# A change to a kernel

A Trainium2 kernel in Tile. Each change is traced through the code before it is run; then its result is given, and at the end why.

## The inputs

The reference program's inputs, by name, type and shape:

~~~text
L0_attn_x: float32 [4, 2048, 256]
L0_attn_qkv_w: float32 [256, 768]
L0_attn_qkv_b: float32 [768]
L0_attn_out_w: float32 [256, 256]
L0_attn_out_b: float32 [256]
L0_ffn_gate_w: float32 [16, 256]
L0_ffn_gate_bias: float32 [16]
L0_ffn_w1: float32 [16, 192, 256]
L0_ffn_w2: float32 [16, 256, 192]
L0_ffn_w3: float32 [16, 192, 256]
L0_ffn_ws1: float32 [192, 256]
L0_ffn_ws2: float32 [256, 192]
L0_ffn_ws3: float32 [192, 256]
L0_c: float32 [4, 256]
L0_wmod: float32 [256, 1536]
~~~

## The kernel

This version passes the check below. Parts that the changes do not touch are left out, as marked.

~~~python
from contextlib import ExitStack
import concourse.bass as bass
import concourse.tile as tile
from concourse import mybir
from concourse.masks import make_causal_mask, make_identity
from concourse._compat import with_exitstack
F32 = mybir.dt.float32
FR = mybir.dt.float32r
BF = mybir.dt.bfloat16
U32 = mybir.dt.uint32
I32 = mybir.dt.int32
AF = mybir.ActivationFunctionType
ALU = mybir.AluOpType
AX = mybir.AxisListType
P = 128
B, T, D = 4, 2048, 256
H, HD = 16, 16
NG = 4
BT = 512
HB = BT // 2
NQ = T // BT
NB = B * NQ
E, I = 16, 192
EW = 2 * 2 * I + 2 * D
N = B * T
TT = 512
REG = N + TT
NT = (4 * N + E * (TT - 1)) // TT
ROW = D + 4 + 4 + 8
VG = 4 * (HD + 1) + 16
# ... lines 31 to 40 stand in the diff
        if len(self.queue) == 1:
# ... lines 42 to 63 stand in the diff
    ctx: ExitStack,
    tc: tile.TileContext,
    x: bass.AP,
    qkv_w: bass.AP,
    qkv_b: bass.AP,
    out_w: bass.AP,
    out_b: bass.AP,
    gate_w: bass.AP,
    gate_bias: bass.AP,
    w_all: bass.AP,
    c: bass.AP,
    wmod: bass.AP,
    rope: bass.AP,
    before: bass.AP,
    small: bass.AP,
    out: bass.AP,
):
    nc = tc.nc
    PSUM = bass.MemoryType.PSUM
    EN = mybir.EngineType
    const = ctx.enter_context(tc.tile_pool(name="const", bufs=1))
    dram = ctx.enter_context(tc.tile_pool(name="dram", bufs=1, space=bass.MemoryType.DRAM))
    ident = const.tile([P, P], F32, name="ident")
    make_identity(nc, ident)
    mhalf = const.tile([P, 4], F32, name="mhalf")
    nc.vector.memset(mhalf, -0.5)
    cT = const.tile([P, 2, B], F32, name="cT")
# ... lines 91 to 99 left out
    befb = const.tile([P, E, E], BF, name="befb")
    nc.vector.tensor_copy(befb, bef)
# ... lines 102 to 104 left out
    earlier = const.tile([P, P], BF, name="earlier")
    nc.gpsimd.memset(earlier, 1.0)
    nc.gpsimd.affine_select(
        out=earlier, in_=earlier, compare_op=ALU.is_gt, fill=0.0, base=0,
        pattern=[[1, P]], channel_multiplier=-1,
    )
    ones = const.tile([P, P], BF, name="ones")
    nc.vector.memset(ones, 1.0)
# ... lines 113 to 133 left out
    def gate(pool, g, name):
        sign = pool.tile(list(g.shape), F32, name=f"sign{name}")
        nc.vector.tensor_scalar(sign, g, 0.0, 2.0, ALU.is_ge, ALU.mult)
# ... lines 137 to 159 left out
                )
        nc.vector.tensor_copy(mod, pm)
        nc.vector.tensor_scalar_add(mod[:, 2:4, :], mod[:, 2:4, :], 1.0)
        rows = mw.tile([B, 4, D], F32, name="rows")
        for m in range(4):
            pr = mp.tile([B, D], F32, name=f"pr{m}")
            for k in range(2):
                nc.tensor.matmul(
                    pr,
                    lhsT=sg[:, k, :],
                    rhs=wm[:, k, (2 + m) * D : (3 + m) * D],
                    start=(k == 0),
                    stop=(k == 1),
                )
            nc.vector.tensor_copy(rows[:, m, :], pr)
        nc.vector.tensor_scalar_add(rows[:, 2, :], rows[:, 2, :], 1.0)
        gate(mw, rows[:, 0, :], "a")
        gate(mw, rows[:, 3, :], "b")
        rowd = dram.tile([B, 4 * D], F32, name="rowd")
        nc.sync.dma_start(rowd, rows.rearrange("b m d -> b (m d)"))
    x1d = [dram.tile([P, 4 * D], F32, name=f"x1d{n}") for n in range(NB)]
    hTd = [dram.tile([P, 2 * BT], F32, name=f"hTd{n}") for n in range(NB)]
    rowx = const.tile([P, NB, 4, 4], U32, name="rowx")
    run = const.tile([P, E], F32, name="run")
    nc.vector.tensor_copy(run, first)
    between = const.tile([1, 1], F32, name="between")
# ... lines 186 to 200 stand in the diff
        return xn
    def transposed(rows, to, pools, psum, tag, evict):
# ... lines 203 to 209 stand in the diff
                    pt[:, t * P : (t + 1) * P], rows[:, t, k * P : (k + 1) * P], ident
                )
            evict(hT[:, k, :], pt, k)
        return hT
# ... lines 214 to 224 stand in the diff
        nc.vector.tensor_add(prs[:, :, 3:5], sg[:, :, 0:2], sg[:, :, 2:4])
# ... lines 226 to 232 stand in the diff
            own = v.unsqueeze(3).to_broadcast(full)
# ... lines 234 to 256 stand in the diff
        rg = yield from ranks(gs, 4, None)
        am = tp.tile([P, 4, E], BF, tag="am", name="am")
        nc.vector.tensor_scalar(
            am.rearrange("p t (g e) -> p (t g) e", e=4),
            rg.rearrange("p t g -> p (t g)").unsqueeze(2).to_broadcast([P, 16, 4]),
            2.0,
# ... lines 263 to 291 stand in the diff
            nc.sync.dma_start(
# ... lines 293 to 313 stand in the diff
                nc.tensor.matmul(
                    lg[:, t, :],
                    lhsT=hT[:, k, t * P : (t + 1) * P],
                    rhs=gwT[:, k, :],
                    start=(k == 0),
# ... lines 319 to 341 stand in the diff
            sel,
            re.unsqueeze(2).to_broadcast(full),
            iota[:, :4].unsqueeze(1).unsqueeze(3).to_broadcast(full),
# ... lines 345 to 357 stand in the diff
                got = tp.tile([P, 4, 4], F32, tag="got", name="got", bufs=1)
                nc.vector.tensor_reduce(got, each, AX.X, ALU.add)
                nc.vector.tensor_copy(rowx[:, n], got)
            else:
                nc.vector.tensor_reduce(to, each, AX.X, ALU.add)
# ... lines 363 to 371 stand in the diff
                    in_=row[:, t, :],
                    in_offset=None,
                )
# ... lines 375 to 382 stand in the diff
    with ExitStack() as actx:
        acst = actx.enter_context(tc.tile_pool(name="acst", bufs=1))
        kvp = actx.enter_context(tc.tile_pool(name="kv", bufs=3))
        xp = actx.enter_context(tc.tile_pool(name="xa", bufs=1))
        tp = actx.enter_context(tc.tile_pool(name="ta", bufs=2))
        ep = actx.enter_context(tc.tile_pool(name="ea", bufs=4))
        psp = actx.enter_context(tc.tile_pool(name="ps", bufs=3, space=PSUM))
        pop = actx.enter_context(tc.tile_pool(name="po", bufs=1, space=PSUM))
        wps = actx.enter_context(tc.tile_pool(name="wps", bufs=1, space=PSUM))
        actx.enter_context(tc.manual_schedule(engines={EN.PE, EN.Activation, EN.DVE, EN.Pool}))
        idb = acst.tile([P, P], BF, name="idb")
        nc.vector.tensor_copy(idb, ident)
        mask = acst.tile([P, 4, P], BF, name="mask")
        make_causal_mask(nc, mask[:, 0, :], NEG)
        for t in range(1, 4):
            nc.vector.tensor_copy(mask[:, t, :], mask[:, 0, :])
        pick = acst.tile([P, P], FR, name="pick")
        nc.vector.memset(pick.bitcast(F32), 0.0)
        for j in range(4):
            nc.vector.memset(pick[32 * j : 32 * j + 2, :].bitcast(F32), 1.0)
        wqkv = acst.tile([P, 2, 3 * D], F32, name="wqkv")
        nc.sync.dma_start(wqkv, qkv_w.rearrange("(k p) n -> p k n", p=P))
        bqkv = acst.tile([P, 3 * D], F32, name="bqkv")
        nc.sync.dma_start(bqkv, qkv_b.partition_broadcast(P))
        wo = acst.tile([P, 2, D], F32, name="wo")
        nc.sync.dma_start(wo, out_w)
        ob = acst.tile([P, D], F32, name="ob")
        nc.sync.dma_start(ob, out_b.partition_broadcast(P))
        rp = acst.tile([P, T // P, 2, 2, HD // 2], F32, name="rp")
        nc.sync.dma_start(rp, rope)
        mparts, mbs = [], []
        for n in range(2):
            t_ = acst.tile([P, 4, 4, 2 + NQ], F32, name=f"mparts{n}")
            nc.gpsimd.memset(t_, NEG)
            mparts.append(t_)
            t_ = acst.tile([P, 4, P], FR, name=f"mb{n}")
            nc.gpsimd.memset(t_.bitcast(F32), 0.0)
            mbs.append(t_)
        va_new = acst.tile([P, NG, 4, VG], F32, name="va")
        vh = va_new[:, :, :, : 4 * (HD + 1)].rearrange("p g t (h e) -> p g t h e", e=HD + 1)
        nc.gpsimd.memset(va_new, 0.0)
        for g in range(NG):
# ... lines 425 to 437 stand in the diff
                    pt,
                    AF.Identity,
                    bias=mod[:, k, b : b + 1],
                    scale=mod[:, 2 + k, b : b + 1],
                )
            hT = yield from transposed(xn, "hT", tp, wps, "w", evict)
            rest = None
            def lower(cols, whole, high, low):
                nc.gpsimd.tensor_tensor(
                    low[:, :, cols], whole, high[:, :, cols].bitcast(F32), ALU.subtract
                )
            def store(half, high, low):
                for c_ in range(4):
                    to = (qd, kd)[c_ // 2][n].rearrange("(h part d) t -> part h d t", part=4, d=HD)
                    to = to[:, 8 * (c_ % 2) : 8 * (c_ % 2) + 8]
                    for part in range(4):
                        of = (high, low, *((high, low) if c_ < 2 else (low, high)))[part]
                        nc.sync.dma_start(
                            to[part][:, :, half * HB : (half + 1) * HB], of[:, c_, :].bitcast(F32)
# ... lines 457 to 463 stand in the diff
                        pq, lhsT=lT[k], rhs=wqkv[:, k, : 2 * D], start=(k == 0), stop=(k == 1)
# ... lines 465 to 476 stand in the diff
                        pv, lhsT=lT[k], rhs=wqkv[:, k, 2 * D :], start=(k == 0), stop=(k == 1)
                    )
                nc.vector.tensor_add(
                    vh[:, :, t, :, 1:],
                    pv.rearrange("p (g h e) -> p g h e", g=NG, e=HD),
                    bqkv[:, 2 * D :].rearrange("p (g h e) -> p g h e", g=NG, e=HD),
                )
                parts = qk.rearrange("p (h e two) -> p h e two", e=HD // 2, two=2)
# ... lines 485 to 491 stand in the diff
                        parts[:, :, :, s].unsqueeze(2).to_broadcast(full),
                        rp[:, qb * 4 + t, s].unsqueeze(1).to_broadcast(full),
                        ALU.mult,
# ... lines 495 to 504 stand in the diff
                        pt[:, c_, :],
                        xr[:, 8 * c_ : 8 * c_ + 8, :].rearrange("p h d -> p (h d)"),
                        ident,
                    )
                if t % 2 == 0:
                    high = tp.tile([P, 4, HB], FR, tag="high", name="high", bufs=1)
                    low = tp.tile([P, 4, HB], FR, tag="low", name="low", bufs=1)
                cols = slice(t % 2 * P, (t % 2 + 1) * P)
                nc.scalar.copy(high[:, :, cols], pt)
# ... lines 514 to 522 stand in the diff
        units = [[(n, g)] for n in range(NQ) for g in range(NG)]
        for n in range(NQ, NB, NQ):
            for pair in ((1, 2), (0, 3)):
                units += [[(n + k, g) for k in pair] for g in range(NG)]
        def pairs(rows, g):
            return rows[2 * g * P : (2 * g + 2) * P, :].rearrange("(q p) t -> p q t", p=P)
        def load(u):
            qt = kvp.tile([P, 2, 2, BT], FR, tag="qt", name="qt")
            for k, (n, g) in enumerate(units[u]):
                nc.sync.dma_start(qt[:, k].bitcast(F32), pairs(qd[n], g))
                qts[n, g] = qt[:, k]
            b, qb = divmod(n, NQ)
            kt = kvp.tile([P, 2, T], FR, tag="kt", name="kt")
            va = kvp.tile([P, T // P, VG], F32, tag="vg", name="vg")
            for kb in range(qb + 1):
                m = b * NQ + kb
                nc.sync.dma_start(
                    kt[:, :, kb * BT : (kb + 1) * BT].bitcast(F32), pairs(kd[m], g)
                )
                nc.sync.dma_start(va[:, 4 * kb : 4 * kb + 4, :], vd[m][:, g])
            for n, g in units[u]:
                kts[n, g], vas[n, g] = kt, va
        mts, turns = {}, []
        def row_max(n, g):
            qb = n % NQ
            qt, kt = qts[n, g], kts[n, g]
            turn_ = len(turns) % 2
            turns.append((n, g))
            parts = mparts[turn_]
            for q in range(2):
                def scores(ps, t, key, width, to, start=True, stop=True):
                    for half in range(2):
                        rows = slice(64 * half, 64 * half + 64)
                        nc.tensor.matmul(
                            ps[:, half, to : to + width],
                            lhsT=qt[rows, q, t * P : (t + 1) * P],
                            rhs=kt[rows, q, key : key + width],
                            start=start,
                            stop=stop,
                            skip_group_check=True,
                        )
                def best(ps, to, width):
                    nc.vector.tensor_reduce(to, ps[:, :, :width], AX.X, ALU.max)
# ... lines 566 to 576 stand in the diff
                        ps[:, half, :],
                        lhsT=idb,
                        rhs=mask.rearrange("p t k -> p (t k)"),
                        start=True,
                        stop=False,
                        skip_group_check=True,
                    )
                for t in range(4):
                    scores(ps, t, qb * BT + t * P, P, t * P, start=False, stop=(t == 3))
                nc.vector.tensor_reduce(
                    mine[:, :, :, 0],
                    ps.rearrange("p h (t k) -> p h t k", k=P),
                    AX.X,
# ... lines 590 to 600 stand in the diff
                parts[:, :, :, : 2 + qb],
                AX.X,
                ALU.max,
# ... lines 604 to 616 stand in the diff
            mt = tp.tile([P, BT], FR, tag="mt", name="mt", bufs=3)
            nc.scalar.copy(mt, pm)
            mts[n, g] = mt
        def max_pieces(unit):
# ... lines 621 to 627 stand in the diff
                atoks[n] = tp.tile([P, 4, D], F32, tag="atok", name="atok")
            pt = wps.tile([P, 4, P], F32, tag="w", name="pot")
            for t in range(4):
                nc.tensor.transpose(pt[:, t, :], osb[:, t * P : (t + 1) * P], ident)
            each = pt.rearrange("p t (j e) -> p t j e", e=32)
            rl = tp.tile([P, 4, 4], F32, tag="rl", name="rl")
            nc.vector.reciprocal(rl, each[:, :, :, 0])
            nc.vector.tensor_tensor(
                atoks[n][:, :, 64 * g : 64 * g + 64].rearrange("p t (j e) -> p t j e", e=HD),
                each[:, :, :, 1 : HD + 1],
                rl.unsqueeze(3).to_broadcast([P, 4, 4, HD]),
                ALU.mult,
            )
            if g == NG - 1:
                ends.add(finish(n))
# ... lines 643 to 653 stand in the diff
                    wog, wo, garow.unsqueeze(1).to_broadcast([P, 2, D]), ALU.mult
                )
                obg = tp.tile([P, D], F32, tag="obg", name="obg", bufs=1)
                nc.gpsimd.tensor_tensor(obg, ob, garow, ALU.mult)
                gates["rows"] = (wog, obg)
# ... lines 659 to 677 stand in the diff
                    for k in range(2):
                        nc.tensor.matmul(
                            ps[:, t, :],
                            lhsT=aT[:, k, at : at + P],
                            rhs=wog[:, k, :],
                            start=(k == 0),
                            stop=(k == 1),
                        )
# ... lines 686 to 693 stand in the diff
        ahead.pulled = 0
        load(0)
        load(1)
        maxes.add(row_max(*units[0][0]))
        maxes.drain()
        after_max.drain()
        for n in range(1, NQ):
            ahead.add(prologue(n))
        for n in range(NQ, NB, NQ):
            for k in (1, 2, 0, 3):
                ahead.add(prologue(n + k))
        need, starts = [], [0]
        order = [n for n in range(1, NQ)]
        order += [n + k for n in range(NQ, NB, NQ) for k in (1, 2, 0, 3)]
        for u, unit in enumerate(units):
            b, qb = divmod(unit[-1][0], NQ)
            blocks = [b * NQ + k for k in range(qb + 1)]
            need.append(max([order.index(n) + 1 for n in blocks if n] + [0]))
            starts.append(starts[-1] + sum(4 * (n % NQ + 1) for n, g in unit))
        marks = [(0, 0)]
        for u in range(len(units)):
            step = starts[u - 1] - (starts[u - 1] - starts[u - 2]) // 3 if u > 1 else 0
            if need[u] > marks[-1][1]:
                marks.append((step, need[u]))
        def due(at):
            for (a0, v0), (a1, v1) in zip(marks, marks[1:]):
                if at <= a1:
                    return int(-(-PIECES * (v0 + (v1 - v0) * (at - a0) / (a1 - a0)) // 1))
            return PIECES * marks[-1][1]
        def weigh(step):
            n, g, k_, nkt, off, es, va = step
            if k_ == 0:
                pos_[0] = pop.tile([P, BT], F32, tag="po", name="po")
            po = pos_[0]
            for j in range(4):
                nc.tensor.matmul(
                    po[32 * j : 32 * j + 32, off:],
                    lhsT=va[:, k_, j * (HD + 1) : j * (HD + 1) + 32],
                    rhs=es[j // 2][:, j % 2, off:],
                    start=(k_ == 0),
                    stop=(k_ == nkt - 1),
                )
            if k_ == nkt - 1:
                osb = tp.tile([P, BT], F32, tag="osb", name="osb", bufs=1)
# ... lines 738 to 744 stand in the diff
            for n, g in unit:
                first_ = 4 * (n % NQ)
                steps_ += [
                    (n, g, k_, first_ + 4, max(0, k_ - first_) * P) for k_ in range(first_ + 4)
                ]
            share = [2.0 - st_[4] / BT for st_ in steps_[: len(steps_) - 2]]
            left = 0
            if u + 1 < len(units):
                left = max_pieces(units[u + 1])
                for n, g in units[u + 1]:
                    maxes.add(row_max(n, g))
            drawn = 0
# ... lines 757 to 764 stand in the diff
                        after_max.pull(1)
                    qt, kt, va, mt = (of.pop((n, g)) for of in (qts, kts, vas, mts))
                if s_ == len(steps_) - len(steps_) // 3 and u + 2 < len(units):
                    ahead.pull(need[u + 2] * PIECES - ahead.pulled)
                    load(u + 2)
                es = [ep.tile([P, 2, BT], F32, tag="e", name="e") for q in range(2)]
                sts = [psp.tile([P, 2, BT], F32, tag="s", name="st") for q in range(2)]
                for q in range(2):
                    for h_ in range(2):
                        rows = slice(64 * h_ + 32 * q, 64 * h_ + 32 * q + 32)
                        nc.tensor.matmul(
                            sts[q][:, h_, off:], lhsT=pick[rows, :], rhs=mt[rows, off:],
                            start=True, stop=False,
                        )
                for q in range(2):
                    for h_ in range(2):
                        rows = slice(64 * h_, 64 * h_ + 64)
                        nc.tensor.matmul(
                            sts[q][:, h_, off:],
                            lhsT=kt[rows, q, k_ * P : (k_ + 1) * P],
                            rhs=qt[rows, q, off:],
                            start=False,
                            stop=True,
                        )
                for q in range(2):
                    nc.scalar.activation(
                        es[q][:, :, off:], sts[q][:, :, off:], AF.Exp, scale=SCALE
                    )
                    if k_ >= nkt - 4:
                        nc.gpsimd.affine_select(
                            out=es[q][:, :, off : off + P],
                            in_=es[q][:, :, off : off + P],
                            compare_op=ALU.is_ge,
                            fill=0.0,
                            base=0,
                            pattern=[[0, 2], [1, P]],
                            channel_multiplier=-1,
                        )
                draw(sum(share[:s_]) + (share[s_] / 2 if s_ < len(share) else 0))
                if held is not None:
                    weigh(held)
# ... lines 806 to 821 stand in the diff
            rest.drain()
    wp = ctx.enter_context(tc.tile_pool(name="wexp", bufs=4))
    xp = ctx.enter_context(tc.tile_pool(name="xm", bufs=3))
    tp = ctx.enter_context(tc.tile_pool(name="tm", bufs=2))
    hp = ctx.enter_context(tc.tile_pool(name="hm", bufs=3))
    gup = ctx.enter_context(tc.tile_pool(name="gu", bufs=4, space=PSUM))
    yps = ctx.enter_context(tc.tile_pool(name="yps", bufs=1, space=PSUM))
    tps = ctx.enter_context(tc.tile_pool(name="tps", bufs=1, space=PSUM))
    def small_tile(name, shape):
        return tp.tile(shape, F32, name=name, bufs=1)
    nrow = small_tile("nrow", [P, E])
    nc.vector.tensor_sub(nrow, run, first)
    more = small_tile("more", [P, E, E])
    nc.vector.tensor_tensor(
        more,
        nrow.unsqueeze(2).to_broadcast([P, E, E]),
        steps.unsqueeze(1).to_broadcast([P, E, E]),
        ALU.is_gt,
    )
    ntile = small_tile("ntile", [P, E])
    nc.vector.tensor_reduce(ntile, more, AX.X, ALU.add)
    nc.vector.tensor_mul(more, bef, ntile.unsqueeze(1).to_broadcast([P, E, E]))
    upto = small_tile("upto", [P, E])
    nc.vector.tensor_reduce(upto, more, AX.X, ALU.add)
    nc.vector.tensor_add(upto, upto, ntile)
    shift = small_tile("shift", [P, E])
    nc.vector.scalar_tensor_tensor(shift, upto, float(TT), run, ALU.mult, ALU.subtract)
    last = small_tile("last", [P, 1])
    nc.vector.tensor_scalar_add(last, upto[:, E - 1 : E], -1.0)
    at = small_tile("at", [P, 1])
    nc.vector.tensor_tensor(at, last, iota_p, ALU.min)
    past = small_tile("past", [P, E])
    nc.vector.tensor_scalar(past, upto, at, None, ALU.is_le)
    tab = small_tile("tab", [P, 3])
    nc.vector.tensor_reduce(tab[:, 0:1], past, AX.X, ALU.add)
# ... lines 857 to 859 left out
    nc.vector.tensor_scalar(into, shift, -1.0, None, ALU.mult)
    nc.vector.tensor_mul(into, into, mine)
    nc.vector.tensor_reduce(tab[:, 1:2], into, AX.X, ALU.add)
    nc.vector.scalar_tensor_tensor(tab[:, 1:2], at, float(TT), tab[:, 1:2], ALU.mult, ALU.add)
    real = small_tile("real", [P, 1])
    nc.vector.tensor_tensor(real, last, iota_p, ALU.is_ge)
    nc.vector.tensor_scalar(tab[:, 2:3], tab[:, 0:1], 5.0, real, ALU.add, ALU.mult)
# ... lines 867 to 886 left out
    def load(i):
# ... lines 888 to 896 left out
        issued.append(d_)
# ... lines 898 to 923 left out
    def silu_mul(to, g, u):
        nc.scalar.activation(to, g, AF.Sigmoid)
        nc.vector.tensor_mul(to, to, g)
        nc.vector.tensor_mul(to, to, u)
# ... lines 928 to 932 left out
    def inner_b(wt, xT):
        gu = gate_up(wt, xT, 2 * P)
        hb = hp.tile([P, TT // 2], F32, tag="hb", name="hb")
        for half in range(2):
            cols = slice(half * TT // 2, (half + 1) * TT // 2)
            silu_mul(hb[64 * half : 64 * half + 64, :], gu[:64, cols], gu[64:, cols])
        return hb
    def outer(wt, ha, hb):
        pss = [yps.tile([P, 2, D], F32, tag=f"y{half}", name=f"y{half}") for half in range(2)]
        for half in range(2):
            for t in range(2):
                at_ = (2 * half + t) * P
                nc.tensor.matmul(
# ... lines 946 to 950 left out
                    skip_group_check=True,
                )
        for t in range(2):
            for half in range(2):
                rows = slice(64 * half, 64 * half + 64)
                nc.tensor.matmul(
# ... lines 957 to 961 left out
                    skip_group_check=True,
                )
        return pss
    def give(i, ha, hb):
        xt = xts.pop(i)
        full = [P, TT // P, 4]
        picked = []
        for k, of in enumerate(
            (xt[:, :, D + 4 : D + 8], iota[:, 1:5].unsqueeze(1).to_broadcast(full))
        ):
            each = tp.tile(full, F32, tag=f"is{k}", name=f"is{k}")
            nc.vector.scalar_tensor_tensor(
                each, xt[:, :, D : D + 4], whose[:, i : i + 1], of, ALU.is_equal, ALU.mult
            )
            got = tp.tile([P, TT // P], F32, tag=f"of{k}", name=f"of{k}")
            nc.vector.tensor_reduce(got, each, AX.X, ALU.add)
            picked.append(got)
        w, slot = picked
        to = tp.tile([P, TT // P], U32, tag="to", name="to")
# ... lines 981 to 985 left out
        nc.vector.scalar_tensor_tensor(there, slot, 0.0, there, ALU.is_gt, ALU.mult)
        nc.vector.scalar_tensor_tensor(to, there, float(i * TT), aside, ALU.add, ALU.add)
        yt = hp.tile([P, TT // P, D], F32, tag="yt", name="yt")
        pss = outer(wts_[i], ha, hb)
        for t in range(TT // P):
# ... lines 991 to 993 left out
            else:
                nc.vector.tensor_scalar(yt[:, t, :], ps, w[:, t : t + 1], None, ALU.mult)
        for t in range(TT // P):
            s_ = nc.gpsimd.indirect_dma_start(
                out=yd[:, :],
                out_offset=bass.IndirectOffsetOnAxis(ap=to[:, t : t + 1], axis=0),
# ... lines 1000 to 1006 left out
    held = None
    with tc.manual_schedule(engines={EN.PE}):
        turn(0)
        for i in range(NT + 1):
# ... lines 1011 to 1014 left out
            if held is not None:
# ... lines 1016 to 1024 left out
    for n in range(NB):
# ... lines 1026 to 1028 left out
        hT = xp.tile([P, 2, BT], F32, tag="hTs", name="hTs")
# ... lines 1030 to 1033 left out
        nc.sync.dma_start(
            yg.rearrange("p t j d -> p t (j d)"),
            yd[4 * n * BT : 4 * (n + 1) * BT, :].rearrange("(t p j) d -> p t (j d)", p=P, j=4),
# ... lines 1037 to 1041 left out
        nc.gpsimd.tensor_tensor(acc, yg[:, :, 0], yg[:, :, 1], ALU.add)
        for half in range(2):
            rows = slice(2 * half, 2 * half + 2)
            nc.vector.tensor_add(acc[:, rows], acc[:, rows], pss[half])
        nc.vector.tensor_mul(acc, acc, gb.unsqueeze(1).to_broadcast([P, 4, D]))
        nc.gpsimd.tensor_tensor(acc, acc, xb, ALU.add)
        nc.sync.dma_start(out[n * BT : (n + 1) * BT, :].rearrange("(t p) d -> p t d", p=P), acc)
def _rope():
    import numpy as np
    inv = np.float32(1.0) / np.float32(10000.0) ** (
        np.arange(0, HD, 2, dtype=np.float32) / np.float32(HD)
# ... lines 1053 to 1057 left out
    return np.ascontiguousarray(tab.reshape(T // P, P, 2, 2, HD // 2).transpose(1, 0, 2, 3, 4))
def kernel(**inputs):
# ... lines 1060 to 1073 left out
    experts.append(packed(*(v[f"ffn_ws{i}"] for i in (1, 3, 2))))
    before = np.tril(np.ones((E, E), np.float32), -1)
# ... lines 1076 to 1094 left out
    args = [
        nc.dram_tensor(k, a.shape, mybir.dt.from_np(a.dtype), kind="ExternalInput").ap()
        for k, a in arrays.items()
    ]
    args.append(nc.dram_tensor("out", (B * T, D), F32, kind="ExternalOutput").ap())
# ... lines 1100 to 1103 left out
~~~

## The check

Each version is built for the chip and then run in the instruction-level simulator with its race detector on. The run must end, and the outputs must be finite and agree with the reference within bounds. A version can fail by a data race, a semaphore race, a deadlock, NaN or inf, wrong values, a read of memory that it has not written, or a refusal by the build. The simulator fills memory that was never written with NaN and refuses most reads of bytes that still belong to an earlier tile. Tile gives a tile its slot at its first write; tiles of one tag take their slots in the order in which the code first writes them, while other ready work may be reordered; a deadlock over slots is found when the kernel is built.

## Change 1, to the kernel above

~~~diff
--- before.py
+++ after.py
@@ -31,10 +31,26 @@
 SCALE = HD**-0.5
 EPS = 1e-5
 NEG = -1e30
+class Budget:
+    def __init__(self):
+        self.bank, self.vector, self.pool = 1, 0.0, 0.0
+    def step(self, vector, pool):
+        self.bank = 1
+        self.vector = min(self.vector + vector, 2.0)
+        self.pool = min(self.pool + pool, 2.5)
+    def has(self, need):
+        bank, vector, pool = need
+        return bank <= self.bank and (not vector or self.vector > 0) and (not pool or self.pool > 0)
+    def take(self, need):
+        bank, vector, pool = need
+        self.bank -= bank
+        self.vector -= vector
+        self.pool -= pool
 class Background:
-    def __init__(self):
+    def __init__(self, budget):
         self.queue = []
-        self.bank = 0
+        self.budget = budget
+        self.need = (0, 0, 0)
         self.pulled = 0
     def add(self, gen):
         self.queue.append(gen)
@@ -42,22 +58,23 @@
             self.ready()
     def ready(self):
         if self.queue:
-            self.bank = next(self.queue[0])
-    def pull(self, n=1, banks=99):
-        used = 0
-        while n > 0 and self.queue and used + self.bank <= banks:
-            used += self.bank
+            self.need = next(self.queue[0])
+    def pull(self, n=1):
+        while n > 0 and self.queue:
+            self.budget.take(self.need)
             n -= 1
             self.pulled += 1
             try:
-                self.bank = next(self.queue[0])
+                self.need = next(self.queue[0])
             except StopIteration:
                 self.queue.pop(0)
-                self.bank = 0
                 self.ready()
-        return used
-    def drain(self, to=0):
-        while len(self.queue) > to:
+    def fill(self, n=99):
+        while n > 0 and self.queue and self.budget.has(self.need):
+            self.pull(1)
+            n -= 1
+    def drain(self):
+        while self.queue:
             self.pull(1)
 @with_exitstack
 def adaln_attention_moe(
@@ -186,15 +203,18 @@
     def normalise(xb, pools, xn):
         mv = pools.tile([P, 4, 2], F32, tag="mv", name="mv")
         for t in range(4):
+            yield 0, 0.6, 0
             st = pools.tile([P, 6], F32, tag="bst", name="bst")
             nc.vector.bn_stats(st, xb[:, t, :])
             nc.vector.bn_aggr(mv[:, t, :], st)
-        yield 0
+        yield 0, 0.2, 1.0
         rs = pools.tile([P, 4], F32, tag="rs", name="rs")
         nc.vector.tensor_scalar_add(rs, mv[:, :, 1], EPS)
         nc.gpsimd.tensor_tensor(rs, rs, mhalf, ALU.pow)
-        yield 0
+        yield 0, 0, 0
         for t in range(4):
+            if t % 2 == 0:
+                yield 0, 0.9, 0
             nc.vector.tensor_scalar(
                 xn[:, t, :], xb[:, t, :], mv[:, t, 0:1], rs[:, t : t + 1], ALU.subtract, ALU.mult
             )
@@ -203,7 +223,7 @@
         hT = pools.tile([P, 2, BT], F32, tag=to, name=to, bufs=1)
         for k in range(2):
             if k:
-                yield 1
+                yield 1, 0, 0
             pt = psum.tile([P, BT], F32, tag=tag, name="pt")
             for t in range(4):
                 nc.tensor.transpose(
@@ -214,11 +234,12 @@
     def route(lg, tp):
         sc = tp.tile([P, 4, E], F32, tag="sc", name="sc")
         nc.scalar.activation(sc, lg, AF.Exp, scale=-1.0)
-        yield 0
+        yield 0, 0.6, 0
         nc.vector.tensor_scalar_add(sc, sc, 1.0)
         nc.vector.reciprocal(sc, sc)
         sb = tp.tile([P, 4, E], F32, tag="sb", name="sb")
         nc.vector.tensor_add(sb, sc, gbias.unsqueeze(1).to_broadcast([P, 4, E]))
+        yield 0, 0.9, 0
         sg = sb.rearrange("p t (g e) -> p (t g) e", e=4)
         prs = tp.tile([P, 16, 6], F32, tag="prs", name="prs", bufs=1)
         nc.vector.tensor_add(prs[:, :, 0:3], sg[:, :, 0:3], sg[:, :, 1:4])
@@ -226,7 +247,7 @@
         nc.vector.tensor_add(prs[:, :, 5:6], sg[:, :, 0:1], sg[:, :, 3:4])
         gs = tp.tile([P, 4, 4], F32, tag="gs", name="gs")
         nc.vector.tensor_reduce(gs.rearrange("p t g -> p (t g)"), prs, AX.X, ALU.max)
-        yield 0
+        yield 0, 0.8, 0
         def ranks(v, k, allowed):
             full = [P, 4, k, k]
             other = v.unsqueeze(2).to_broadcast(full)
@@ -234,23 +255,21 @@
             eng = nc.gpsimd if k == E else nc.vector
             gt = tp.tile(full, BF, tag=f"gt{k}", name=f"gt{k}", bufs=1)
             nc.vector.tensor_tensor(gt, other, own, ALU.is_gt)
+            if k == E:
+                yield 0, 1.2, 0
             eq = tp.tile(full, BF, tag=f"eq{k}", name=f"eq{k}", bufs=1)
             nc.vector.tensor_tensor(eq, other, own, ALU.is_equal)
-            if k == E:
-                yield 0
-            eng.tensor_tensor(
-                eq, eq, befb[:, :k, :k].unsqueeze(1).to_broadcast(full), ALU.mult
-            )
-            if k == E:
-                yield 0
-            eng.tensor_tensor(gt, gt, eq, ALU.add)
-            if k == E:
-                yield 0
+            with_ = befb[:, :k, :k].unsqueeze(1).to_broadcast(full)
+            todo = [(eq, eq, with_, ALU.mult), (gt, gt, eq, ALU.add)]
             if allowed is not None:
-                eng.tensor_tensor(gt, gt, allowed.unsqueeze(2).to_broadcast(full), ALU.mult)
-            if k == E:
-                yield 0
-                yield 0
+                todo.append((gt, gt, allowed.unsqueeze(2).to_broadcast(full), ALU.mult))
+            for out, in0, in1, op in todo:
+                for t in (slice(0, 2), slice(2, 4)) if k == E else (slice(0, 4),):
+                    if k == E:
+                        yield 0, 0, 1.1
+                    eng.tensor_tensor(out[:, t], in0[:, t], in1[:, t], op)
+            yield 0, 0, 0
+            yield 0, 1.2 if k == E else 0.6, 0
             rk = tp.tile([P, 4, k], F32, tag=f"rk{k}", name=f"rk{k}")
             nc.vector.tensor_reduce(rk, gt, AX.X, ALU.add)
             return rk
@@ -263,29 +282,27 @@
             None,
             ALU.is_lt,
         )
-        yield 0
+        yield 0, 1.2, 0
         re = yield from ranks(sb, E, am)
-        yield 0
+        yield 0, 0.7, 0
         ch = tp.tile([P, 4, E], F32, tag="ch", name="ch")
         nc.vector.scalar_tensor_tensor(ch, re, 4.0, am, ALU.is_lt, ALU.mult)
         w = tp.tile([P, 4, E], F32, tag="w", name="w")
         nc.vector.tensor_mul(w, ch, sc)
         den = tp.tile([P, 4], F32, tag="den", name="den")
         nc.vector.tensor_reduce(den, w, AX.X, ALU.add)
+        yield 0, 0.9, 0
         nc.vector.tensor_scalar_add(den, den, 1e-20)
         nc.vector.reciprocal(den, den)
         nc.vector.tensor_mul(w, w, den.unsqueeze(2).to_broadcast([P, 4, E]))
         nc.vector.tensor_scalar_mul(w, w, 2.5)
-        yield 0
         return re, ch, w
     modbs = [None, None]
     def send(n, xp, tp, psum, tag):
-        yield 0
+        yield 0, 0, 0
         row = xp.tile([P, 4, ROW], F32, tag="xs", name="row")
         xb = row[:, :, :D]
         nc.sync.dma_start(xb, x1d[n].rearrange("p (t d) -> p t d", d=D))
-        for _ in range(3):
-            yield 0
         if modbs[1] != n // NQ:
             modbs[1] = n // NQ
             modb = tp.tile([P, 2, D], F32, tag="modb", name="modb", bufs=1)
@@ -293,21 +310,23 @@
                 modb.rearrange("p m d -> p (m d)"), rowd[n // NQ, D : 3 * D].partition_broadcast(P)
             )
             modbs[0] = modb
+        for _ in range(3):
+            yield 0, 0, 0
         h = yield from normalise(xb, tp, xb)
-        yield 0
         for m, op in ((1, ALU.mult), (0, ALU.add)):
             for t in (slice(0, 2), slice(2, 4)):
+                yield 0, 0, 1.3
                 nc.gpsimd.tensor_tensor(
                     h[:, t], h[:, t], modbs[0][:, m, :].unsqueeze(1).to_broadcast([P, 2, D]), op
                 )
-                yield 0
-        yield 1
+        yield 0, 0, 0
+        yield 1, 0, 0
         def evict(to, pt, k):
             nc.scalar.copy(to, pt)
         hT = yield from transposed(h, "hT2", tp, psum, tag, evict)
         nc.sync.dma_start(hTd[n], hT.rearrange("p k t -> p (k t)"))
-        yield 0
-        yield 1
+        yield 0, 0, 0
+        yield 1, 0, 0
         lg = psum.tile([P, 4, E], F32, tag=tag, name="lg")
         for t in range(4):
             for k in range(2):
@@ -319,23 +338,31 @@
                     stop=(k == 1),
                 )
         re, ch, w = yield from route(lg, tp)
+        yield 0, 0.2, 0
         chb = tp.tile([P, 4, E], BF, tag="chb", name="chb")
         nc.vector.tensor_copy(chb, ch)
-        yield 0
-        yield 1
-        pk = psum.tile([P, 2, 4, E], F32, tag=tag, name="pk")
-        for k, m in enumerate((earlier, ones)):
-            nc.tensor.matmul(
-                pk[:, k].rearrange("p t e -> p (t e)"),
-                lhsT=m,
-                rhs=chb.rearrange("p t e -> p (t e)"),
-                start=True,
-                stop=True,
-            )
+        yield 0, 0, 0
+        yield 1, 0.5, 0
+        pk = psum.tile([P, 5, E], F32, tag=tag, name="pk")
+        flat = chb.rearrange("p t e -> p (t e)")
+        to = pk.rearrange("p t e -> p (t e)")
+        nc.tensor.matmul(
+            to[:, : 4 * E], lhsT=earlier, rhs=flat, start=True, stop=False, skip_group_check=True
+        )
+        for t in range(1, 5):
+            for at, width in (((t, 5 - t),) if t < 4 else ((4, 1),)):
+                nc.tensor.matmul(
+                    to[:, at * E : (at + width) * E],
+                    lhsT=ones,
+                    rhs=flat[:, : width * E],
+                    start=False,
+                    stop=(t == 4),
+                    skip_group_check=True,
+                )
         pos = tp.tile([P, 4, E], F32, tag="pos", name="pos")
-        for t in range(4):
-            nc.vector.tensor_add(pos[:, t, :], pk[:, 0, t, :], run)
-            nc.vector.tensor_add(run, run, pk[:, 1, t, :])
+        nc.vector.tensor_add(pos, pk[:, :4, :], run.unsqueeze(1).to_broadcast([P, 4, E]))
+        nc.vector.tensor_add(run, run, pk[:, 4, :])
+        yield 0, 0.9, 0
         full = [P, 4, 4, E]
         sel = tp.tile(full, F32, tag="sel", name="sel", bufs=1)
         nc.vector.tensor_tensor(
@@ -345,13 +372,13 @@
             ALU.is_equal,
         )
         nc.vector.tensor_mul(sel, sel, ch.unsqueeze(2).to_broadcast(full))
-        yield 0
         iotas = iota.unsqueeze(1).unsqueeze(2).to_broadcast(full)
         for of, to in (
             (pos.unsqueeze(2).to_broadcast(full), None),
             (w.unsqueeze(2).to_broadcast(full), row[:, :, D + 4 : D + 8]),
             (iotas, row[:, :, D : D + 4]),
         ):
+            yield 0, 1.0, 0
             each = tp.tile(full, F32, tag="each", name="each", bufs=1)
             nc.vector.tensor_mul(each, sel, of)
             if to is None:
@@ -363,9 +390,10 @@
         nc.vector.tensor_scalar_add(
             row[:, :, D + 8 :], four.unsqueeze(2).to_broadcast([P, 4, 8]), 4.0 * n * BT
         )
-        yield 0
+        yield 0, 0, 0
         for t in range(4):
             for j in range(4):
+                yield 0, 0, 1.1
                 s_ = nc.gpsimd.indirect_dma_start(
                     out=xs[:, :],
                     out_offset=bass.IndirectOffsetOnAxis(ap=rowx[:, n, t, j : j + 1], axis=0),
@@ -375,8 +403,6 @@
                 tc.declare_no_dep(s_.ins, group="rows", reason="rows are distinct")
                 tc.add_to_no_dep_group("rows", s_.ins)
                 nc.gpsimd.memset(between, 0.0)
-                if (t, j) != (3, 3):
-                    yield 0
     qd = [dram.tile([2 * NG * P, BT], F32, name=f"qd{n}") for n in range(NB)]
     kd = [dram.tile([2 * NG * P, BT], F32, name=f"kd{n}") for n in range(NB)]
     vd = [dram.tile([P, NG, 4, VG], F32, name=f"vd{n}") for n in range(NB)]
@@ -425,13 +451,13 @@
             nc.gpsimd.memset(vh[:, g, :, :, 0:1], 1.0)
         def prologue(n):
             b, qb = divmod(n, NQ)
-            yield 0
+            yield 0, 0, 0
             xb = xp.tile([P, 4, D], F32, tag="xp", name="xb")
             nc.sync.dma_start(xb, x[n * BT : (n + 1) * BT, :].rearrange("(t p) d -> p t d", p=P))
             for _ in range(3):
-                yield 0
+                yield 0, 0, 0
             xn = yield from normalise(xb, tp, xb)
-            yield 1
+            yield 1, 0, 0
             def evict(to, pt, k):
                 nc.scalar.activation(
                     to,
@@ -457,7 +483,7 @@
                         )
             for t in range(4):
                 lT = [hT[:, k, t * P : (t + 1) * P] for k in range(2)]
-                yield 1
+                yield 1, 0.7, 0
                 pq = wps.tile([P, BT], F32, tag="w", name="pq")
                 for k in range(2):
                     nc.tensor.matmul(
@@ -465,12 +491,12 @@
                     )
                 qk = tp.tile([P, 2 * D], F32, tag="qk", name="qk", bufs=1)
                 nc.vector.tensor_add(qk, pq, bqkv[:, : 2 * D])
-                yield 0
+                yield 0, 0, 1.3 if rest is not None else 0
                 if rest is not None:
                     lower(*rest)
                     if t == 2:
                         store(0, *rest[2:])
-                yield 1
+                yield 1, 0.4, 0
                 pv = wps.tile([P, D], F32, tag="w", name="pv")
                 for k in range(2):
                     nc.tensor.matmul(
@@ -485,7 +511,7 @@
                 full = [P, 2 * H, 2, HD // 2]
                 prod = []
                 for s in range(2):
-                    yield 0
+                    yield 0, 0, 1.3
                     r_ = tp.tile(full, F32, tag=f"r{s}", name=f"r{s}", bufs=1)
                     nc.gpsimd.tensor_tensor(
                         r_,
@@ -495,10 +521,10 @@
                     )
                     prod.append(r_.rearrange("p h a e -> p h (a e)"))
                 xr = prod[0]
-                yield 0
+                yield 0, 0, 1.3
                 nc.gpsimd.tensor_tensor(xr, xr, prod[1], ALU.add)
-                yield 0
-                yield 1
+                yield 0, 0, 0
+                yield 1, 0, 0
                 pt = wps.tile([P, 4, P], F32, tag="w", name="ptq")
                 for c_ in range(4):
                     nc.tensor.transpose(
@@ -514,9 +540,9 @@
                 whole = tp.tile([P, 4, P], F32, tag="whole", name="whole", bufs=1)
                 nc.scalar.copy(whole, pt)
                 rest = (cols, whole, high, low)
-            yield 0
+            yield 0, 0, 1.3
             lower(*rest)
-            yield 0
+            yield 0, 0, 0
             store(1, *rest[2:])
             nc.sync.dma_start(vd[n], va_new)
         qts, kts, vas = {}, {}, {}
@@ -566,11 +592,11 @@
                 mine = parts[:, 2 * q : 2 * q + 2]
                 for kb in range(qb):
                     for t in range(4):
-                        yield 0
+                        yield 0, 1.15, 0
                         ps = psp.tile([P, 2, BT], F32, tag="s", name="ps")
                         scores(ps, t, kb * BT, BT, 0)
                         best(ps, mine[:, :, t, 2 + kb], BT)
-                yield 0
+                yield 0, 1.15, 0
                 ps = psp.tile([P, 2, BT], F32, tag="s", name="ps")
                 for half in range(2):
                     nc.tensor.matmul(
@@ -590,11 +616,11 @@
                     ALU.max,
                 )
                 for t in range(1, 4):
-                    yield 0
+                    yield 0, 0.15 + 0.27 * t, 0
                     ps = psp.tile([P, 2, BT], F32, tag="s", name="ps")
                     scores(ps, t, qb * BT, t * P, 0)
                     best(ps, mine[:, :, t, 1], t * P)
-            yield 0
+            yield 0, 0.8, 0
             negm = tp.tile([P, 2, 2, 4], F32, tag="negm", name="negm")
             nc.vector.tensor_reduce(
                 negm.rearrange("p q h t -> p (q h) t"),
@@ -604,13 +630,12 @@
                 negate=True,
             )
             mb = mbs[turn_].rearrange("p t (h q e) -> p q h t e", h=2, q=2)
-            for q in range(2):
-                nc.vector.tensor_copy(mb[:, q, :, :, 0], negm[:, q])
-                nc.vector.tensor_sub(mb[:, q, :, :, 1], negm[:, q], mb[:, q, :, :, 0].bitcast(F32))
+            nc.vector.tensor_copy(mb[:, :, :, :, 0], negm)
+            nc.vector.tensor_sub(mb[:, :, :, :, 1], negm, mb[:, :, :, :, 0].bitcast(F32))
             after_max.add(max_rows(n, g, mbs[turn_]))
         def max_rows(n, g, mb):
-            yield 0
-            yield 1
+            yield 0, 0, 0
+            yield 1, 0, 0
             pm = wps.tile([P, BT], F32, tag="w", name="pmx")
             for t in range(4):
                 nc.tensor.transpose(pm[:, t * P : (t + 1) * P], mb[:, t, :].bitcast(F32), ident)
@@ -621,7 +646,7 @@
             return sum(8 * (n % NQ + 1) + 1 for n, g in unit)
         atoks = {}
         def divided(n, g, osb):
-            yield 1
+            yield 1, 0.7, 0
             if g == 0:
                 while len(atoks) > 1:
                     ends.pull(1)
@@ -643,11 +668,10 @@
         gates = {}
         def finish(n):
             b = n // NQ
-            yield 0
+            yield 0, 0, 0
             if gates.get("batch") != b:
                 gates["batch"] = b
-                garow = tp.tile([P, 2 * H, 2, HD // 2], F32, tag="r1", name="garow", bufs=1)
-                garow = garow.rearrange("p h a e -> p (h a e)")[:, :D]
+                garow = tp.tile([P, D], F32, tag="garow", name="garow", bufs=1)
                 nc.sync.dma_start(garow, rowd[b, :D].partition_broadcast(P))
                 wog = tp.tile([P, 2, D], F32, tag="wog", name="wog", bufs=1)
                 nc.gpsimd.tensor_tensor(
@@ -659,19 +683,19 @@
             wog, obg = gates["rows"]
             xb = xp.tile([P, 4, D], F32, tag="xf", name="xb")
             nc.sync.dma_start(xb, x[n * BT : (n + 1) * BT, :].rearrange("(t p) d -> p t d", p=P))
-            yield 1
+            yield 1, 0, 0
             def evict(to, pt, k):
                 nc.scalar.copy(to, pt)
             aT = yield from transposed(atoks[n], "aT", tp, wps, "w", evict)
             atoks.pop(n)
             halves = (slice(0, 2), slice(2, 4))
             for t in halves:
-                yield 0
+                yield 0, 0, 1.3
                 nc.gpsimd.tensor_tensor(
                     xb[:, t], xb[:, t], obg.unsqueeze(1).to_broadcast([P, 2, D]), ALU.add
                 )
             for t2 in range(2):
-                yield 1
+                yield 1, 0.7, 0
                 ps = wps.tile([P, 2, D], F32, tag="w", name="pj")
                 for t in range(2):
                     at = (2 * t2 + t) * P
@@ -686,8 +710,8 @@
                 nc.vector.tensor_add(xb[:, halves[t2]], xb[:, halves[t2]], ps)
             nc.sync.dma_start(x1d[n], xb.rearrange("p t d -> p (t d)"))
             after.add(send(n, xp, tp, wps, "w"))
-        ahead, maxes, after_max = Background(), Background(), Background()
-        over, ends, after = Background(), Background(), Background()
+        budget = Budget()
+        ahead, maxes, after_max, over, ends, after = (Background(budget) for _ in range(6))
         ahead.add(prologue(0))
         ahead.drain()
         PIECES = ahead.pulled
@@ -738,7 +762,7 @@
                 nc.scalar.copy(osb, po)
                 over.add(divided(n, g, osb))
         pos_ = [None]
-        at = owed = 0
+        at = 0
         held = None
         for u, unit in enumerate(units):
             steps_ = []
@@ -757,8 +781,9 @@
             def draw(upto):
                 nonlocal drawn
                 want = min(left, -(-left * upto // sum(share)))
-                maxes.pull(int(want - drawn))
-                drawn = max(drawn, int(want))
+                n = min(int(want - drawn), 1 if want - drawn < 3 else 2)
+                maxes.pull(n)
+                drawn += n
             for s_, (n, g, k_, nkt, off) in enumerate(steps_):
                 if k_ == 0:
                     while (n, g) not in mts:
@@ -806,16 +831,15 @@
                 draw(sum(share[: s_ + 1]))
                 held = (n, g, k_, nkt, off, es, va)
                 at += 1
-                banks = 1
-                banks -= over.pull(1, banks)
-                banks -= after_max.pull(1, banks)
-                banks -= ends.pull(2, banks)
-                behind = due(at) - ahead.pulled
-                banks -= ahead.pull(behind, banks + (behind > 4))
-                owed = min(owed + 1.4, 4) if after.queue else 0
-                had = after.pulled
-                after.pull(int(owed), max(banks, 0))
-                owed -= after.pulled - had
+                part = (BT - off) / BT
+                budget.step(1.6 + 2.2 * part, (1.6 if k_ < nkt - 4 else 0.8) + 2.2 * part)
+                over.fill(1)
+                after_max.fill(1)
+                ends.fill(2)
+                if due(at) > ahead.pulled + 8:
+                    ahead.pull(due(at) - ahead.pulled - 8)
+                ahead.fill(due(at) - ahead.pulled)
+                after.fill(3)
             maxes.drain()
         weigh(held)
         for rest in (over, ends, after):
~~~

### Trace

1. Hunks in diff order.
- `Budget`, `Background`: `pull` loses its bank limit, `fill` is new, yields become triples. Emission order only.
- `normalise`, `route`: yields added or moved.
- `ranks`: yield between `gt` and `eq`; GpSimd ops split into `t` halves (tags `gt16`, `eq16`, bufs=1).
- `send`: `modb` load moved before the three yields; `pk` becomes `[P, 5, E]` with five matmuls in one PSUM tag `w` tile; `pos` and `run` take two adds.
- `prologue`, `row_max`, `max_rows`, `divided`: triples; the `mb` copy and subtract merge over `q`.
- `finish`: `garow` gets its own tag, `[P, D]` F32.
- `draw` caps its pull at 1 or 2; the step tail uses `fill`.

2. Generator protocol. `ready` stores a triple and `pull` takes it. After `StopIteration`, `ready` loads the next generator's first yield, or the queue is empty and `fill` stops on `self.queue`. Every printed yield is a triple, including `yield 0, 1.2 if k == E else 0.6, 0`. Prologue pieces by count: 4 + 8 (`normalise`: 4+1+1+2) + 1 + 1 + 4×8 + 2 = 48, the same for every `n`, so `PIECES` stays valid. In `row_max`, 2(4qb+1+3)+1 = 8(qb+1)+1 yields still match `max_pieces`.

3. `draw`. Can `n` go negative? `want` is monotone in `upto` and `drawn` never exceeds it, so n ≥ 0. Pieces may lag, and `maxes.drain()` at the unit's end emits them. The `while (n, g) not in mts` loop then pulls `after_max`, whose generator `row_max` has already added. Two generators per unit use `mparts` turns 0 and 1 in sequence. Can `row_max` overwrite `mbs[turn_]` before the `max_rows` of two turns earlier is emitted? In a two-item unit [A, B], A's `mt` is forced at its `k_ == 0` and B's at B's. C (next unit) shares A's turn and writes `mb` after A's read, because A was forced before step 0's draw. D shares B's turn. B's `max_rows` sits at the head of `after_max`, which gets `fill(1)` each step, second in line for the bank. D's `mb` write is the last piece of all, near the unit's end, after B's forced pull. The order holds.

4. The `pk` matmuls, with flat blocks c0..c3 of 16 columns each.
- First: columns 0:64 get `earlier`·c0..c3, `start=True`.
- t=1: at=1, width=4, columns 16:80, rhs c0..c3. Block 4 gets sum(c3).
- t=2: at=2, width=3, columns 32:80, rhs c0..c2.
- t=3: at=3, width=2, columns 48:80, rhs c0, c1.
- t=4: at=4, width=1, columns 64:80, rhs c0.

Block 1 = prefix(c1)+Σc0; block 2 = prefix(c2)+Σc1+Σc0; block 3 = prefix(c3)+Σc2+Σc1+Σc0; block 4 = Σc3+Σc2+Σc1+Σc0. That equals the removed loop, where `run` grew per `t`.

5. Does block 4 add onto stale data, since no `start=True` matmul writes columns 64:80? The Trainium skill, "PSUM — Partial Sum Buffer", states that the first matmul clears the written-bits of the whole 2 KiB bank on the quadrants it writes, and a later matmul without the flag overwrites where the bit is clear. The tile is 5×16×4 = 320 bytes in one bank, on 128 partitions. So t=1 overwrites columns 64:80 and adds on 16:64. The same page says matmuls complete in program order. No yield lies between the five matmuls, so no other `start=True` reaches the bank. Counts up to 512 are exact in fp32 from bf16 0/1 inputs. Both adds have one PSUM input, and `pos` reads `run` before the update, a dependency Tile tracks.

6. Does a `w` PSUM tile (one slot) live across a yield, with its reader emitted behind another user's write? `pq`, `pv`, `ptq`, `pmx`, `pot`, `pj`, `pt` are consumed inside their piece. `lg` is read by the `Exp` before `route`'s first yield. `pk` is read by both adds before `yield 0, 0.9, 0`. Two bank pieces in one step, as a forced `ahead.pull` allows, therefore only serialise.

7. Shared SBUF tags across generators. `normalise` runs in both `prologue` and `send` on `tp`. Tag `mv` (bufs=2) is first written in piece 1 and last read in piece 8; one generator per queue is active, so at most two are live. `rs` is the same. `bst` is written and read within a piece. A prologue's next `mv` needs the slot of its own finished predecessor or a finished `send`, both emitted earlier. `transposed` uses distinct tags `hT`, `aT`, `hT2`.

8. `modb` (bufs=1) now loads one piece after `send` starts. The previous `send` has emitted all its reads, since `after` is sequential, so the slot frees. `rowd` is written before attention. `garow` is written by its DMA and read by `wog` and `obg` in the same piece; growth is 1 KiB per partition, and the SBUF total cannot be formed from the printed pools. Leaving tag `r1` removes a coupling with the prologue.

9. `ranks`. For k=4 the slice is `0:4`, and `gt4` is reduced two yields later by the same generator. For k=16 the halves cover t 0:2 and 2:4 for eq·with, gt+eq, gt·allowed in that order, each on its own elements of every partition. `with_[:, t]` slices a broadcast dimension, giving `[P, 2, 16, 16]`. The loop names `out` and `t` are local to `ranks`, so the kernel's `out` is untouched. `am` is written after `rg` returns.

10. Merged `mb` ops. `mb[:, :, :, :, 0]` is `[P, q, h, t]` with element steps 32, 64, 128, three free dimensions, matching `negm` `[P, 2, 2, 4]` whose `(q h)` order follows `parts[:, 2q : 2q+2]`. The subtract reads column 0 after the copy and writes column 1; same bytes as the removed loop.

11. Can budget starvation break a dependence? `step` adds at least 1.6+0.55 vector and 0.8+0.55 pool each step. `over.fill(1)` comes first with bank=1. Tag `osb` has bufs=1: the next `osb` copy on ScalarE must follow `divided`'s emission. The shortest gap is 4 steps, and `divided` needs only vector > 0 after the step's credit. A step adds 2.15 to 3.8, capped at 2.0. Debits come from up to four `maxes` pieces of 1.15 (two draws), plus fills that stop once negative. For unit 0 drawing g+1, 9 pieces cost about 1.15, .42, .69, .96 twice plus 0.8 = 7.2 over 4 steps crediting 3.8+3.25+2.7+2.15 = 11.9. Long units draw 33 pieces, about 35, over 16 steps crediting about 57. Forced `ahead` pulls average 0.17 vector a piece. The balance turns positive within such gaps, most likely on every step.

12. `load(u + 2)` still follows `ahead.pull(need[u + 2] * PIECES - ahead.pulled)`, unconditional, so `qd`, `kd`, `vd` are written first. `atoks` keeps its `ends.pull(1)` guard. `after` may lag and is drained at the end.

13. Forecast. No certain fault is found. The riskiest new access is block 4 of `pk`, closed by `start=True` on the first matmul into that bank. Remaining doubts are a starved `divided` against `osb` and 1 KiB of SBUF growth. A pass is expected.

Verdict before the run: it passes the check (chance of passing: 72 in 100).

### Result

The version deadlocked.

~~~text
DeadlockException: Deadlock detected!
Tile xb_2770 (needed by I-2771, InstDMACopy from kernel.py::685) is waiting for a slot of tag 'xf' of pool 'xa' (bufs=1); all of that tag's slots are held by xb_2174.
Tile garow_9996 (needed by I-9997, InstDMACopy from kernel.py::675) is waiting for a slot of tag 'garow' (without tag= or offset=, a tile's tag is its name) of pool 'ta' (bufs=1); all of that tag's slots are held by garow_2168.
Tile modb_10163 (needed by I-10164, InstDMACopy from kernel.py::309) is waiting for a slot of tag 'modb' (without tag= or offset=, a tile's tag is its name) of pool 'ta' (bufs=1); all of that tag's slots are held by modb_2776.
Tile xb_2306 (needed by I-2307, InstDMACopy from kernel.py::456) is waiting for a slot of tag 'xp' of pool 'xa' (bufs=1); all of that tag's slots are held by xb_1165.
Tile kt_1289 (needed by I-1291, InstDMACopy from kernel.py::565) is waiting for a slot of tag 'kt' (without tag= or offset=, a tile's tag is its name) of pool 'kv' (bufs=3); all of that tag's slots are held by kt_1132, kt_681, kt_884.
Tile osb_960 (needed by I-961, InstTensorCopy from kernel.py::762) is waiting for a slot of tag 'osb' (without tag= or offset=, a tile's tag is its name) of pool 'ta' (bufs=1); all of that tag's slots are held by osb_757.
Tile vg_1290 (needed by I-1292, InstDMACopy from kernel.py::568) is waiting for a slot of tag 'vg' (without tag= or offset=, a tile's tag is its name) of pool 'kv' (bufs=3); all of that tag's slots are held by vg_1133, vg_682, vg_885.
Tile pq_979 (needed by I-980, InstMatmult from kernel.py::489) is waiting for a slot of tag 'w' of pool 'wps' (bufs=1); all of that tag's slots are held by ptq_971.
If the tiles on a line above must be live at the same time, raise bufs= for their tag or give some of them another tag.
  line 1124, in kernel: with tile.TileContext(nc) as tc:
~~~

## Trying a fix

ScalarE cannot write `osb_960` because `osb_757` holds the only `osb` slot. `ptq_971` waits for its copies behind I-961 on ScalarE, and `pq_979` waits for `ptq_971`. So the `divided` that reads `osb_757` was emitted too late. `over.fill(1)` requires `self.vector > 0`, but `pull` charges the drains before the loop as well: `prologue(0)` costs 8.8 and the first `row_max` 7.24, a debt of 16.04. Each four-step unit credits 11.9 and draws 7.24, leaving at best -11.38, then -6.72, when the second `osb` falls due; forced `ahead` pulls deepen this. Step 11 omitted the opening debt. A repair must emit `divided` before the slot is reused, whatever the budget, and clear the startup debt. The guard belongs in `weigh`, where the reuse occurs.

~~~diff
--- before.py
+++ after.py
@@ -722,4 +722,5 @@
         maxes.drain()
         after_max.drain()
+        budget.vector = budget.pool = 0.0
         for n in range(1, NQ):
             ahead.add(prologue(n))
@@ -759,4 +760,5 @@
                 )
             if k_ == nkt - 1:
+                over.drain()
                 osb = tp.tile([P, BT], F32, tag="osb", name="osb", bufs=1)
                 nc.scalar.copy(osb, po)
~~~

`over.drain()` emits every reader of the previous `osb` before the next is written, so ScalarE and TensorE cannot wait on each other over that slot. `divided` consumes its `w` tile within its piece and still pulls `ends` for `atoks`. No tile or byte is added. The reset lets `fill` work from the first step. The risk left is a fault that the deadlock hid, such as wrong values from `pk` or a build refusal; by the trace's steps 4, 5 and 7 neither is expected. Chance of passing: 86 in 100.

The patched version passed the check.

The pass confirms that the two hunks together remove the deadlock; the patched version was not run on a chip. The patch cures the fault. `over.drain()` gives up the budget's pacing of any `divided` still queued there. The cause's "must [...] clear the startup debt" is false: `drain` ignores the balance, so the guard alone orders this reuse. Resetting the balance only lets `fill` emit queued pieces sooner. The cause's "Each four-step unit credits 11.9 and draws 7.24" holds for the first three units only: the fourth draws the two-block `row_max` of the next unit, 2×(4×1.15 + 3.22) + 0.8 = 16.44. The balances given up to the second `osb` stand.

## Why change 1 failed

The deciding rule comes from the message and the code: `osb` has `bufs=1`, so the next `nc.scalar.copy(osb, po)` waits for the transposes in `divided`. Under `tc.manual_schedule` TensorE must therefore reach those transposes without waiting for anything that stands behind that copy on ScalarE. Emitting `divided` before the copy ensures this. The kernel before the change had the same `osb` lines. There `over.pull(1, banks)` with `banks = 1` emitted `divided` in the step that queued it.

On a chip. The build stops while the instructions are being ordered, so no program exists and nothing reaches a chip.

The trace in hindsight. Step 11 asked the right question, "the next `osb` copy on ScalarE must follow `divided`'s emission", and closed it with "The balance turns positive within such gaps". It compared 7.2 of debits with 11.9 of credits inside one unit and assumed an opening balance near zero. No step charged the drains before the loop to the shared `budget`, although the printed `pull` takes on every piece, `drain` calls `pull`, and `step` caps the balance only from above.

The prologue sum is 4×0.6 + 0.2 + 2×0.9 + 4×(0.7 + 0.4), an average of 0.18 over 48 pieces, not 0.17. Step 13 listed the starved `divided` only as a doubt and ranked `pk` higher; the patched version keeps the `pk` matmuls.

To carry over. When an unconditional pull of a generator becomes a pull gated by a shared budget, carry the balance from its initial value through every ungated `take`, drains before the loop included. Then check that the readers of each `bufs=1` tile are emitted before the next write of that tag, or at least ahead of any work on their engine that waits for something behind that write.
